# A change to a kernel

A Trainium2 kernel in raw Bass. Each change is traced through the code before it is run; then its result is given, and at the end why.

## The inputs

From the reference program:

~~~python
kernel_name = 'mk_decoder_preln_d1_seqx_r4_24f6f0'
~~~

The reference program's inputs, by name, type and shape:

~~~text
x: float32 [2, 1024, 256]
ctx_1024: float32 [2, 77, 256]
L0_attn_qkv_w: float32 [256, 768]
L0_attn_qkv_b: float32 [768]
L0_attn_out_w: float32 [256, 256]
L0_attn_out_b: float32 [256]
L0_attn_g_attn: float32 [256]
L0_attn_b_attn: float32 [256]
L0_attn_g1: float32 [256]
L0_attn_b1: float32 [256]
L0_attn_g2: float32 [256]
L0_attn_b2: float32 [256]
L0_attn_w_ctx: float32 [256, 256]
L0_attn_w_x: float32 [256, 256]
L0_attn_b_inl: float32 [256]
L0_attn_ff_w1: float32 [256, 1024]
L0_attn_ff_b1: float32 [1024]
L0_attn_ff_w2: float32 [1024, 256]
L0_attn_ff_b2: float32 [256]
L0_xattn_Wq: float32 [256, 256]
L0_xattn_bq: float32 [256]
L0_xattn_Wk: float32 [256, 256]
L0_xattn_bk: float32 [256]
L0_xattn_Wv: float32 [256, 256]
L0_xattn_bv: float32 [256]
L0_xattn_Wo: float32 [256, 256]
L0_xattn_bo: float32 [256]
L0_ffn_W_in: float32 [2040, 256]
L0_ffn_b_in: float32 [2040]
L0_ffn_W_out: float32 [256, 2040]
~~~

## The kernel

This version passes the check below. Parts that the changes do not touch are left out, as marked.

~~~python
from contextlib import ExitStack
import concourse.bass as bass
from concourse import mybir
F32 = mybir.dt.float32
F32R = mybir.dt.float32r
BF16 = mybir.dt.bfloat16
ALU = mybir.AluOpType
ACT = mybir.ActivationFunctionType
AX_X = mybir.AxisListType.X
P = 128
BATCH, SEQ, D = 2, 1024, 256
TOK = BATCH * SEQ
KT = D // P
CH = 512
NCH = TOK // CH
TPC = CH // P
HEADS, HD = 16, 16
CTX = 77
CTXP = 78
FF = 1024
FT = FF // P
NITER, DT = 8, 0.1
TREES, DEPTH = 8, 7
NODES = 2 ** (DEPTH + 1) - 1
INNER = 2 ** DEPTH - 1
LEAVES = NODES - INNER
EPS = 1e-5
SCALE = HD ** -0.5
R2 = 3 * HD
LOW = -1e30
VEC = {}
# ... lines 32 to 35 left out
NVEC = sum(n for _, n in VEC.values())
HT = P // HD
QUADS = HT // 4
ITS = KT * BATCH
def layer(nc, a, out_t):
    q3, xq3 = [nc.dram_tensor(n, (HT, 3, HD, KT * TOK), F32).ap() for n in ("q3", "xq3")]
    k3 = nc.dram_tensor("k3", (HT, 3, HD, KT * TOK), F32).ap()
    xk3 = nc.dram_tensor("xk3", (HT, 3, HD, KT * BATCH * CTXP), F32).ap()
    o3, xo3 = [nc.dram_tensor(n, (ITS, HT, 2, HD, SEQ), F32).ap() for n in ("o3", "xo3")]
    r3, xr3 = [nc.dram_tensor(n, (ITS, HT, SEQ), F32).ap() for n in ("r3", "xr3")]
    ctx = ExitStack()
    with ctx:
        def sb(name, shape, dt=F32, stack=ctx):
            return stack.enter_context(nc.sbuf_tensor(name, shape, dt))
        def sem(name):
            return ctx.enter_context(nc.semaphore(name))
        psum = ctx.enter_context(nc.psum_tensor("psum", [P, 8, CH], F32))
        pflat = psum[:].rearrange("p b n -> p (b n)")
        def bank(i, n=CH):
            return psum[:, i, 0:n]
        def dbank(i):
            return pflat[:, bass.ds(i * CH, CH)]
        def tok(t, k, c):
            return t[:, k, bass.ds(c * CH, CH)]
# ... lines 60 to 74 left out
        row_max = sb("row_max", [P, 32])
        neg_max = sb("neg_max", [32, P], F32R)
        def v_(name, i=0, rows=P):
            at = VEC[name][0] + i
            return vec[0:rows, at:at + 1]
# ... lines 80 to 89 left out
        den = sb("den", [P, KT, TOK], F32, s_self)
        prob = sb("prob", [P, 2, 2, 2, CH], F32, s_self)
        q2 = sb("q2", [P, 2, 2, SEQ], F32R, s_self)
        q1 = sb("q1", [P, 2, SEQ], F32R, s_self)
        k1 = sb("k1", [P, 2, 4, SEQ], F32R, s_self)
# ... lines 95 to 150 left out
        class Norm:
            mean, d_ready, sq, var, sd, rs, bc = [
                sem(f"ln_{s}") for s in ("mean", "d_ready", "sq", "var", "sd", "rs", "bc")]
            def __init__(self, at, src, ready, per, d, mean_bank, var_bank, gain=None):
                self.src, self.ready, self.per, self.d = src, ready, per, d
                self.mean_bank, self.var_bank, self.gain = mean_bank, var_bank, gain
                self.at = at * NCH
                self.out = sem(f"ln{at + 1}_out")
                if gain or at == 0:
                    self.scaled = sem(f"ln{at + 1}_scaled")
# ... lines 161 to 168 left out
        qk_st, xq_st = [[sem(f"{n}{half}") for half in range(2)] for n in ("qk_st", "xq_st")]
        xk_st, xk_in = sem("xk_st"), sem("xk_in")
        xq_ps, xq_hi_s, xq_free, xk_ps, xk_hi_s, xk_free, xv_ps, xv_done = [
            sem(n) for n in ("xq_ps", "xq_hi_s", "xq_free", "xk_ps", "xk_hi_s", "xk_free", "xv_ps", "xv_done")]
        attn_ready, op_ps, ctx_ready = sem("attn_ready"), sem("op_ps"), sem("ctx_ready")
        y_ready, z_ps, u_ready, a_ready, vel_ready = [
            sem(n) for n in ("y_ready", "z_ps", "u_ready", "a_ready", "vel_ready")]
        ff1_ps, gelu, ff2_ps, x3 = sem("ff1_ps"), sem("gelu"), sem("ff2_ps"), sem("x3")
        xattn_ready, xo_ps = sem("xattn_ready"), sem("xo_ps")
        lg_ps, silu_ready, dec_ready, cnt_ps, msk_ready, msk_used, tree_out = [
            sem(n) for n in ("lg_ps", "silu_ready", "dec_ready", "cnt_ps", "msk_ready", "msk_used", "tree_out")]
        class Attention:
            def __init__(self, name, steps, units, lead, causal, keys, width, scratch, bufs, recip_qd):
                self.steps, self.units, self.causal, self.keys, self.width = steps, units, causal, keys, width
                self.q3, self.o3, self.r3 = scratch
                (self.q1, self.k1, self.q2, self.k2, self.vq, self.prob, self.sums, self.recip, self.den,
                 self.out) = bufs
                self.recip_qd = recip_qd
                self.ld1, self.ld2, self.o_st, self.stage_free, self.num = [[sem(f"{name}_{s}{qd}") for qd in range(QUADS)]
                                                           for s in ("ld1", "ld2", "o_st", "stage_free", "num")]
                (self.s1_ps, self.s1_free, self.mx, self.mx_ps, self.neg, self.mrow, self.st_ps,
                 self.prob_ready, self.prob_masked, self.vq_ready, self.pv_ps, self.o_done,
                 self.sums_in, self.rec, self.rec_st, self.den_in) = [sem(f"{name}_{s}") for s in (
                    "s1_ps", "s1_free", "mx", "mx_ps", "neg", "mrow", "st_ps", "prob_ready", "prob_masked",
                    "vq_ready", "pv_ps", "o_done","sums_in", "rec", "rec_st", "den_in")]
                self.ld1_n = 16 * 5 if causal else 16
                self.ld2_n = 16 * 3 if causal else 16
                self.nsteps = len(self.steps)
                self.nunits = len(self.units)
                self.ndiag = sum(st[3] for st in self.steps)
                self.nbanks = 3 if self.nunits % 3 == 0 else 2
                todo = [(1, u) for u in range(lead, self.nunits)] + [(2, u) for u in range(lead)]
                cols = [self.units[u][3] + 64 for _, u in todo]
                size = [CH - st[2] + 64 for st in self.steps]
                self.plan, at = [[] for _ in steps], 0
                for s in range(self.nsteps):
                    while at < len(todo) and (s == self.nsteps - 1 or
                                              sum(cols[:at]) * sum(size) < sum(cols) * sum(size[:s + 1])):
                        self.plan[s].append(todo[at])
                        at += 1
                self.lead = lead
            def share(self, s, quarter):
                n = len(self.plan[s])
                return self.plan[s][n * quarter // 4:n * (quarter + 1) // 4]
        self_steps = [(c, kt, max(0, (kt - TPC * c) * P), kt >= TPC * c, kt == 0, kt == TPC * (c + 1) - 1)
                      for c in range(SEQ // CH) for kt in range(TPC * (c + 1))]
        self_units = [(h, i, kh * CH, min(CH, (i + 1) * P - kh * CH), i // TPC == kh)
                      for h in range(4) for i in range(SEQ // P) for kh in range(i // TPC + 1)]
        cross_steps = [(c, 0, 0, False, True, True) for c in range(SEQ // CH)]
        cross_units = [(h, i, 0, CTXP, False) for i in range(0, SEQ // P, 4) for h in range(4)]
        SA = Attention("sa", self_steps, self_units, 8, True, P, SEQ, (q3, o3, r3),
                       (q1, k1, q2, k2, vq, prob, sums, recip, den, nrm), 0)
        XA = Attention("xa", cross_steps, cross_units, 8, False, CTX, CTXP, (xq3, xo3, xr3),
                       (xq1, xk1, xq2, xk2, xvq, xprob, xsums, xrecip, xden, wide), 1)
        def chunk_pairs(eng, body):
            with eng.Fori(0, NCH // 2) as cc:
                for half in range(2):
                    body(2 * cc + half, half)
        def flat(t):
            return t[:].rearrange("p k t -> p (k t)")
        def over_iterations(eng, body, peel_first=False):
            if peel_first:
                for qd in range(QUADS):
                    body(0, qd, 2)
            with eng.Fori(int(peel_first), ITS - 1) as it:
                for qd in range(QUADS):
                    body(it, qd, 2)
            for qd in range(QUADS):
                body(ITS - 1, qd, QUADS - 1 - qd)
        def after(it, qd, d):
            return it + (qd + d) // QUADS, (qd + d) % QUADS
        def store_parts(sp, out3, part_hi, part_lo, m_of, half, at, done, r_lo):
            for r in range(3):
                part = part_lo if r == r_lo else part_hi
                sp.dma_start(out3[:, r, :, at], part[:, half, m_of, :]).then_inc(done, 16)
        def pack(eng, A, it, qd):
            eng.wait_ge(A.o_done, 2 * (2 * it + qd) + 3)
            eng.sem_inc(passed, 1)
            eng.dma_start(A.o3[bass.ds(it, 1), 4 * qd:4 * qd + 4].rearrange("o h s d n -> (o h s d) n"),
                          stage[:, qd, :]).then_inc(A.o_st[qd], 16)
            eng.wait_ge(A.o_st[qd], 16 * it + 16)
            eng.sem_inc(A.stage_free[qd], 1)
            eng.dma_start(flat(A.out)[64 * qd:64 * qd + 64, bass.ds(it * SEQ, SEQ)],
                          A.o3[bass.ds(it, 1), 4 * qd:4 * qd + 4, 0].rearrange("o h d n -> (o h) d n"))\
                .then_inc(A.num[qd], 16)
            if qd == QUADS - 1:
                eng.wait_ge(A.rec, it + 1)
                eng.sem_inc(passed, 1)
                eng.dma_start(A.sums[:], A.o3[bass.ds(it, 1), :, 1, 0].rearrange("o h (s n) -> (o h) s n", s=HD))\
                    .then_inc(A.sums_in, 16)
        def spread(eng, A, it):
            eng.wait_ge(A.rec, it + 2)
            eng.sem_inc(passed, 1)
            eng.dma_start(A.r3[bass.ds(it, 1)].rearrange("o h (s n) -> (o h s) n", s=HD), A.recip[:])\
                .then_inc(A.rec_st, 16)
            eng.wait_ge(A.rec_st, 16 * it + 48)
            eng.sem_inc(passed, 1)
            eng.dma_start(flat(A.den)[:, bass.ds(it * SEQ, SEQ)],
                          A.r3[bass.ds(it, 1)].rearrange("o h (u n) -> (o h) u n", u=1).to_broadcast([HT, HD, SEQ]))\
                .then_inc(A.den_in, 16)
        block = ctx.enter_context(nc.Block())
        @block.sync
        def _(sp):
# ... lines 272 to 282 left out
            def load_first(A, it, qd):
                sp.wait_ge(A.mx_ps, 2 * it + qd + 1)
                sp.sem_inc(passed, 1)
                sp.dma_start(A.q1[0:4 * HD, qd, :].bitcast(F32),
                             A.q3[4 * qd:4 * qd + 4, 0, :, bass.ds(it * SEQ, SEQ)].rearrange("h d t -> d h t"))\
                    .then_inc(A.ld1[qd], 16)
                if A.causal:
                    for h in range(4):
                        sp.dma_start(A.k1[h:4 * HD:4, qd, h, :].bitcast(F32),
                                     k3[4 * qd + h, 0, :, bass.ds(it * SEQ, SEQ)]).then_inc(A.ld1[qd], 16)
            def load_second(A, it, qd):
                sp.wait_ge(A.pv_ps, 2 * (2 * it + qd) + 2)
                sp.sem_inc(passed, 1)
                at = bass.ds(it * SEQ, SEQ)
                sp.dma_start(A.q2[0:2 * R2, qd, :, :].bitcast(F32),
                             A.q3[4 * qd:4 * qd + 4, :, :, at].rearrange("(p j) r d t -> (j r d) p t", p=2))\
                    .then_inc(A.ld2[qd], 16)
                if A.causal:
                    for j in range(2):
                        sp.dma_start(A.k2[R2 * j:R2 * j + R2, qd, :, j, :].bitcast(F32),
                                     k3[4 * qd + j:4 * qd + 4:2, :, :, at].rearrange("p r d t -> (r d) p t"))\
                            .then_inc(A.ld2[qd], 16)
            def load_max(A, it, qd):
                sp.wait_ge(A.neg, 2 * it + qd + 2)
                sp.sem_inc(passed, 1)
                sp.dma_start(A.q2[2 * R2:2 * R2 + 2, qd, :, :].bitcast(F32), neg_max[:].bitcast(F32))\
                    .then_inc(A.mrow, 16)
            def attention(A, packs):
                sp.sem_inc(A.mrow, 16)
                load_first(A, 0, 0)
                load_second(A, 0, 0)
                load_first(A, 0, 1)
                load_max(A, 0, 0)
                def quad(it, qd, more):
                    first = isinstance(it, int) and it == 0
                    if more == 2:
                        load_first(A, *after(it, qd, 2))
                    if more >= 1:
                        load_second(A, *after(it, qd, 1))
                    if packs and not (first and qd == 0):
                        pack(sp, A, *after(it, qd, -1))
                    if qd == 1 and not first:
                        spread(sp, A, it - 1)
                    if more >= 1:
                        load_max(A, *after(it, qd, 1))
                over_iterations(sp, quad, True)
                if packs:
                    pack(sp, A, ITS - 1, QUADS - 1)
                spread(sp, A, ITS - 1)
            for half in range(2):
                sp.wait_ge(qk_st[half], 16 * 12 * (NCH // 2 + 1))
            sp.wait_ge(consts, 1)
            attention(SA, True)
            sp.wait_ge(attn_ready, NCH)
            for t, n in ((wff1, "wff1"), (wff2, "wff2"), (wx4, "wx4"), (win, "win"), (ctx_t, "ctxT"),
                         (wout_in[0:INNER], "wout_in"), (wout_leaf, "wout_leaf"), (sel_f[0:INNER], "sel"),
                         (xvbias, "xvbias")):
                sp.dma_start(t[:] if t in (wff1, wff2, wx4, win, ctx_t, wout_leaf, xvbias) else t, a[n])\
                    .then_inc(w_late, 16)
            sp.wait_ge(res2, 2 * NCH)
            sp.dma_start(x0[:], a["xT"]).then_inc(x0_in, 16)
            with sp.Fori(0, NCH // 2) as cc:
                for half in range(2):
                    c = 2 * cc + half
                    for m in range(KT):
                        sp.wait_ge(xq_free, 2 * c + m + 1)
                        sp.sem_inc(passed, 1)
                        store_parts(sp, xq3, xpart_hi, xpart_lo, m, half, bass.ds(c * CH + m * TOK, CH),
                                    xq_st[half], 2)
            sp.wait_ge(xk_free, KT)
            for m in range(KT):
                for r in range(3):
                    part = xk_lo if r == 1 else xk_hi
                    sp.dma_start(xk3[:, r, :, m * BATCH * CTXP:(m + 1) * BATCH * CTXP], part[:, m, :])\
                        .then_inc(xk_st, 16)
            sp.wait_ge(consts, 3)
            sp.wait_ge(xk_st, 16 * 3 * KT)
            for qd in range(QUADS):
                for h in range(4):
                    sp.dma_start(xk1[h:4 * HD:4, qd, h, :].bitcast(F32), xk3[4 * qd + h, 0]).then_inc(xk_in, 16)
                for j in range(2):
                    sp.dma_start(xk2_all[R2 * j:R2 * j + R2, qd, :, j, :].bitcast(F32),
                                 xk3[4 * qd + j:4 * qd + 4:2].rearrange("p r d t -> (r d) p t")).then_inc(xk_in, 16)
            for half in range(2):
                sp.wait_ge(xq_st[half], 16 * 6 * (NCH // 2 + 1))
            attention(XA, False)
            with sp.Fori(0, NCH) as c:
                sp.wait_ge(tree_out, 2 * c + 2 + 2)
                sp.dma_start(out_t[:, :, bass.ds(c * CH, CH)], res[:, :, bass.ds(c * CH, CH)]).then_inc(out_st, 16)
            sp.wait_ge(out_st, 16 * NCH)
        @block.gpsimd
        def _(pool):
            def preset(q1, k1, q2, k2, vq, sums, nth):
                pool.memset(k1[:].bitcast(F32), 0.0)
                pool.memset(q1[:].bitcast(F32), 0.0)
                pool.memset(k2[:].bitcast(F32), 0.0)
                pool.memset(vq[:], 1.0)
                pool.memset(sums[:], 1.0).then_inc(zeros_set, 1)
# ... lines 381 to 384 left out
                for j in range(2):
                    row = k2[2 * R2:2 * R2 + 2, :, :, j, :].rearrange("r b p n -> r (b p) n")
                    pool.tensor_scalar(row, row.bitcast(F32), ident[2 * R2:2 * R2 + 2, 2 * R2 + j:2 * R2 + j + 1],
                                       None, ALU.mult).then_inc(ones_set, 1)
                pool.wait_ge(ones_set, 3 * nth)
                pool.sem_inc(consts, 1)
# ... lines 391 to 394 left out
            preset(q1, k1, q2, k2, vq, sums, 1)
            def attention(A, vals, ready):
                def copy_values(it, qd):
                    pool.wait_ge(A.pv_ps, 2 * (2 * it + qd) + 2)
                    if A.causal:
                        src = vals[:, bass.ds(it, 1), :, 64 * qd:64 * qd + 64]\
                            .rearrange("p o t (h d) -> p (o t) h d", h=4)
                    else:
                        src = vals[0:A.keys, bass.ds(it, 1), 64 * qd:64 * qd + 64]\
                            .rearrange("p o (h d) -> p o h d", h=4)
                    if not A.causal:
                        pool.tensor_copy(A.k2[:, qd], xk2_all[:, qd, :, :, bass.ds(it * CTXP, CTXP)].bitcast(F32))
                    pool.tensor_copy(A.vq[0:A.keys, qd, :, :, 0:HD], src).then_inc(A.vq_ready, 1)
                pool.wait_ge(*ready)
                copy_values(0, 0)
                def quad(it, qd, more):
                    n = 2 * it + qd
                    first = isinstance(it, int) and it == 0
                    if more >= 1:
                        copy_values(*after(it, qd, 1))
                    if not A.causal and not (first and qd == 0):
                        pack(pool, A, *after(it, qd, -1))
                    for s, (c, kt, q0, diag, first, last) in enumerate(A.steps):
                        if not diag:
                            continue
                        for p in range(2):
                            pool.wait_ge(A.prob_ready, 2 * (n * A.nsteps + s) + p + 3)
                            pool.sem_inc(passed, 1)
                            blk = A.prob[:, s % 2, p, :, q0:q0 + P]
                            pool.affine_select(out=blk, in_=blk, compare_op=ALU.is_ge, fill=0.0, base=0,
                                               pattern=[[0, 2], [1, P]], channel_multiplier=-1)\
                                .then_inc(A.prob_masked, 1)
                over_iterations(pool, quad, not A.causal)
                if not A.causal:
                    pack(pool, A, ITS - 1, QUADS - 1)
            attention(SA, values, (v_done, 16))
            pool.wait_ge(w_out3, 48)
            pool.wait_ge(attn_ready, NCH)
            pool.tensor_scalar(wx01[:], w3[:, :, 2 * D:3 * D], DT * DT, None, ALU.mult).then_inc(wx01_ready, 1)
            pool.memset(vel[:], 0.0).then_inc(scan_init, 1)
            for u in range(2 * NCH):
# ... lines 436 to 453 left out
            preset(xq1, xk1, xq2, xk2_all, xvq, xsums, 2)
            pool.wait_ge(xk_in, 16 * 6 * QUADS)
            attention(XA, xvals, (xv_done, 2))
        @block.scalar
        def _(act):
# ... lines 459 to 462 left out
            def squares(L):
                def chunk(c, half):
                    act.wait_ge(L.d_ready, 2 * (L.at + c) + 2)
                    act.wait_ge(L.var, L.at + c + 1)
                    act.activation(square[:, :, half * CH:(half + 1) * CH], L.d[:, :, bass.ds(c * CH, CH)],
                                   ACT.Square).then_inc(L.sq, 1)
                chunk_pairs(act, chunk)
            def deviation(L):
                def chunk(c, half):
                    act.wait_ge(L.var, L.at + c + 3)
                    act.wait_ge(L.rs, L.at + c + 1)
                    act.activation(sd[:, half, 0, :], dbank(L.var_bank(c))[:, 0:TPC], ACT.Sqrt, bias=v_("eps"))\
                        .then_inc(L.sd, 1)
                chunk_pairs(act, chunk)
            def add_bias(L):
                with act.Fori(0, NCH) as c:
                    for k in range(KT):
                        act.wait_ge(L.scaled, 2 * c + k + 1)
                        act.activation(tok(nrm, k, c), tok(nrm, k, c), ACT.Identity, bias=v_(L.gain[1], k))\
                            .then_inc(L.out, 1)
            squares(ln1)
            def both_deviations(c, half):
                act.wait_ge(ln1.var, c + 3)
                act.wait_ge(ln1.rs, c + 1)
                act.activation(sd[:, half, 0, :], dbank(ln1.var_bank(c))[:, 0:TPC], ACT.Sqrt, bias=v_("eps"))\
                    .then_inc(ln1.sd, 1)
                act.wait_ge(v2, c + 1)
                act.activation(sd[:, half, 1, :], sd[:, half, 1, :], ACT.Sqrt, bias=v_("eps")).then_inc(sd2, 1)
# ... lines 491 to 499 left out
            with act.Fori(0, NCH // 2) as cc:
                for half in range(2):
                    act.wait_ge(qk_st[half], 16 * 12 * cc + 16 * 12)
                    for m in range(4):
                        act.wait_ge(qk_ps, 4 * (2 * cc + half) + m + 1)
                        act.activation(part_hi[:, half, m, :].bitcast(F32R), bank(m), ACT.Identity,
                                       bias=v_("bqk", m)).then_inc(qk_hi, 1)
            def attention(A):
                act.sem_inc(A.prob_ready, 2)
                act.sem_inc(A.o_done, 1)
                for qd in range(QUADS):
                    act.sem_inc(A.stage_free[qd], 1)
                def quad(it, qd, more):
                    n = 2 * it + qd
                    for s, (c, kt, q0, diag, first, last) in enumerate(A.steps):
                        g = n * A.nsteps + s
                        for p in range(2):
                            act.wait_ge(A.st_ps, 2 * g + p + 1)
                            act.activation(A.prob[0:A.keys, s % 2, p, :, q0:CH],
                                           psum[0:A.keys, 2 * p:2 * p + 2, q0:CH], ACT.Exp, scale=SCALE)\
                                .then_inc(A.prob_ready, 1)
                        if s > 0 and A.steps[s - 1][5]:
                            read_out(it, qd, A.steps[s - 1][0])
                    read_out(it, qd, A.steps[-1][0])
                def read_out(it, qd, c):
                    n = 2 * it + qd
                    act.wait_ge(A.pv_ps, 2 * n + c + 1 + 4)
                    act.wait_ge(A.stage_free[qd], it + 1)
                    act.activation(stage[:, qd, c * CH:(c + 1) * CH], bank(4), ACT.Copy).then_inc(A.o_done, 1)
                over_iterations(act, quad)
            attention(SA)
            act.wait_ge(v_ps, 8)
            for i, n in enumerate(("wo", "wctx", "wx")):
                act.dma_start(w3[:, :, i * D:(i + 1) * D], a[n]).then_inc(w_out3, 16)
            act.wait_ge(attn_ready, NCH)
            with act.Fori(0, NCH) as c:
                for m in range(KT):
# ... lines 537 to 560 left out
            with act.Fori(0, NCH // 2) as cc:
                for half in range(2):
                    c = 2 * cc + half
                    act.wait_ge(xq_st[half], 16 * 6 * cc + 16 * 6)
                    for m in range(KT):
                        act.wait_ge(xq_ps, 2 * c + m + 1)
# ... lines 567 to 587 left out
        def _(dve):
            dve.sem_inc(qk_free, 4)
            dve.wait_ge(c_in, 64)
            def center(L):
                with dve.Fori(0, NCH) as c:
                    dve.wait_ge(L.mean, L.at + c + 1)
                    for k in range(KT):
                        dve.tensor_tensor(tok(L.d, k, c), tok(L.src, k, c), dbank(L.mean_bank(c)), ALU.subtract)\
                            .then_inc(L.d_ready, 1)
            def scale(L):
                def invert(c, half):
                    dve.wait_ge(L.sd, L.at + c + 1)
                    dve.wait_ge(L.bc, L.at + c + 1)
                    dve.reciprocal(rs[:, half, 0, :], sd[:, half, 0, :]).then_inc(L.rs, 1)
                chunk_pairs(dve, invert)
                with dve.Fori(0, NCH) as c:
                    dve.wait_ge(L.bc, L.at + c + 3)
                    r = dbank(L.var_bank(c))
                    for k in range(KT):
                        if L.gain:
                            dve.scalar_tensor_tensor(tok(nrm, k, c), tok(L.d, k, c), v_(L.gain[0], k), r,
                                                     ALU.mult, ALU.mult).then_inc(L.scaled, 1)
                        else:
                            dve.tensor_tensor(tok(nrm, k, c), tok(L.d, k, c), r, ALU.mult).then_inc(L.out, 1)
            center(ln1)
            dve.sem_inc(ln1.rs, 2)
            def invert_both(c, half):
                r, r2 = rs[:, half, 0, :], rs[:, half, 1, :]
                dve.wait_ge(ln1.sd, c + 1)
                dve.wait_ge(ln1.bc, c + 1)
                dve.reciprocal(r, sd[:, half, 0, :]).then_inc(xl_ready, 1)
                dve.wait_ge(xl_ready, c + 1)
                dve.tensor_tensor(r2, r, r, ALU.mult).then_inc(r1sq, 1)
                dve.wait_ge(r1sq, c + 1)
                dve.tensor_tensor(sd[:, half, 1, :], r2, dbank(ln1.var_bank(c))[:, 0:TPC], ALU.mult).then_inc(v2, 1)
                dve.wait_ge(sd2, c + 1)
                dve.reciprocal(r2, sd[:, half, 1, :]).then_inc(ln1.rs, 1)
            chunk_pairs(dve, invert_both)
            with dve.Fori(0, NCH) as c:
# ... lines 627 to 631 left out
                for k in range(KT):
                    dve.scalar_tensor_tensor(tok(nrm, k, c), tok(res, k, c), v_("g_attn", k), dbank(ln1.mean_bank(c)),
                                             ALU.mult, ALU.mult).then_inc(ln1.scaled, 1)
            with dve.Fori(0, NCH // 2) as cc:
                for half in range(2):
                    c = 2 * cc + half
                    dve.wait_ge(qk_st[half], 16 * 12 * cc + 16 * 12)
                    for m in range(4):
                        dve.wait_ge(qk_hi, 4 * c + m + 1)
                        dve.scalar_tensor_tensor(part_lo[:, half, m, :].bitcast(F32R), bank(m), v_("bqk", m),
                                                 part_hi[:, half, m, :], ALU.add, ALU.subtract).then_inc(qk_free, 1)
            dve.wait_ge(w_in3, 32)
            for u in range(8):
                dve.wait_ge(v_ps, u + 1)
                for t in range(2):
                    b, tt = u // 4, 2 * (u % 4) + t
                    dve.tensor_tensor(values[:, b::2, tt, :],
                                      psum[:, 4 + u % 4, t * D:(t + 1) * D].rearrange("p (k f) -> p k f", k=KT),
                                      vbias[:].rearrange("p (k f) -> p k f", k=KT), ALU.add).then_inc(v_done, 1)
            def attention(A):
                dve.sem_inc(A.s1_free, A.nbanks)
                dve.sem_inc(A.neg, 1)
                dve.sem_inc(A.rec_st, 32)
                if A.causal:
                    dve.sem_inc(A.sums_in, 16)
                dve.wait_ge(consts, 1 if A.causal else 3)
                def maximum(it, qd, u):
                    n = 2 * it + qd
                    h, i, k0, nk, diag = A.units[u]
                    row = 16 * (h % 2) + 8 * (h // 2) + i
                    dve.wait_ge(A.s1_ps, n * A.nunits + u + 1)
                    if A.causal and u == 0 and not (isinstance(n, int) and n == 0):
                        dve.wait_ge(A.mx, n)
                    if A.causal:
                        at = 2 * row + k0 // CH
                        dve.tensor_reduce(part_max[:, at:at + 1], psum[:, 5 + u % A.nbanks, 0:nk], AX_X, ALU.max)\
                            .then_inc(A.s1_free, 1)
                    else:
                        dve.tensor_reduce(row_max[:, row:row + 4],
                                          psum[:, 5 + u % A.nbanks, 0:4 * nk].rearrange("p (i k) -> p i k", i=4), AX_X, ALU.max)\
                            .then_inc(A.s1_free, 1)
                def gather(it, qd):
                    n = 2 * it + qd
                    if A.causal:
                        dve.wait_ge(A.s1_free, (n + 1) * A.nunits + A.nbanks)
                        dve.wait_ge(A.mx_ps, n + 2)
                        dve.tensor_reduce(row_max[:], part_max[:].rearrange("p (r h) -> p r h", h=2), AX_X, ALU.max)\
                            .then_inc(A.mx, 1)
                def negate(it, qd):
                    n = 2 * it + qd
                    dve.wait_ge(A.mx_ps, n + 1 + 2)
                    dve.wait_ge(A.mrow, 16 * n + 16)
                    dve.tensor_scalar(neg_max[:], psum[0:32, 7, 0:P], -1.0, None, ALU.mult).then_inc(A.neg, 1)
                def invert(it):
                    if A.causal:
                        dve.wait_ge(A.sums_in, 16 * it + 16)
                    elif not (isinstance(it, int) and it == 0):
                        dve.wait_ge(A.sums_in, 16 * it)
                    dve.wait_ge(A.rec_st, 16 * it + 16)
                    dve.reciprocal(A.recip[:], A.sums[:]).then_inc(A.rec, 1)
                for u in range(A.nunits):
                    maximum(0, 0, u)
# ... lines 694 to 699 left out
                def quad(it, qd, more):
                    todo = [(d, u) for step in A.plan for d, u in step]
                    if more == 0 and qd == A.recip_qd:
                        invert(it)
                    for k, (d, u) in enumerate(todo):
                        if d <= more:
                            maximum(*after(it, qd, d), u)
                        if k == len(todo) // 2 and qd == A.recip_qd and more:
                            invert(it)
                        if (d, u) == (1, A.nunits - 1) and more:
                            gather(*after(it, qd, 1))
                        if (d, u) == (2, 1) and A.causal and more:
                            negate(*after(it, qd, 1))
                    if not A.causal and more == 2:
                        negate(*after(it, qd, 2))
                over_iterations(dve, quad, not A.causal)
                invert(ITS)
            def normalize(A, ready):
                for qd in range(QUADS):
                    dve.wait_ge(A.num[qd], 16 * ITS)
                dve.wait_ge(A.den_in, 16 * ITS)
                with dve.Fori(0, NCH) as c:
                    num, den = A.out[:, :, bass.ds(c * CH, CH)], A.den[:, :, bass.ds(c * CH, CH)]
                    dve.tensor_tensor(num, num, den, ALU.mult).then_inc(ready, 1)
            attention(SA)
            normalize(SA, attn_ready)
            with dve.Fori(0, NCH) as c:
                for m in range(KT):
                    dve.wait_ge(ctx_ready, 2 * c + m + 1)
                    dve.tensor_tensor(tok(res, m, c), tok(attn_o, m, c), tok(res, m, c), ALU.add).then_inc(res1, 1)
            center(ln2)
            scale(ln2)
            dve.wait_ge(scan_init, 1)
            with dve.Fori(0, NITER) as s:
                for u in range(2 * NCH):
                    at = slice((u // 2) * CH, (u // 2 + 1) * CH)
                    dve.wait_ge(u_ready, 8 * s + u + 1)
                    dve.wait_ge(y_ready, 8 * s + u + 1)
                    dve.scalar_tensor_tensor(act_u[:, u % 2, at], nrm[:, u % 2, at], -DT * DT, act_u[:, u % 2, at],
                                             ALU.mult, ALU.add).then_inc(a_ready, 1)
                    dve.wait_ge(a_ready, 8 * s + u + 1)
                    dve.scalar_tensor_tensor(vel[:, u % 2, at], vel[:, u % 2, at], 1 - DT, act_u[:, u % 2, at],
                                             ALU.mult, ALU.add).then_inc(vel_ready, 1)
            with dve.Fori(0, NCH) as c:
                for m in range(KT):
                    dve.wait_ge(y_ready, 2 * NCH * NITER + 2 * c + m + 1)
                    dve.scalar_tensor_tensor(tok(res, m, c), tok(nrm, m, c), DT * DT, tok(res, m, c),
                                             ALU.mult, ALU.add).then_inc(res2, 1)
            center(ln3)
            scale(ln3)
# ... lines 750 to 759 left out
            with dve.Fori(0, NCH // 2) as cc:
                for half in range(2):
                    c = 2 * cc + half
                    dve.wait_ge(xq_st[half], 16 * 6 * cc + 16 * 6)
                    for m in range(KT):
                        dve.wait_ge(xq_hi_s, 2 * c + m + 1)
                        dve.scalar_tensor_tensor(xpart_lo[:, half, m, :].bitcast(F32R), dbank(2 * c + m),
                                                 v_("xbq", m), xpart_hi[:, half, m, :], ALU.add, ALU.subtract)\
                            .then_inc(xq_free, 1)
            for m in range(KT):
                dve.wait_ge(xk_hi_s, m + 1)
                dve.scalar_tensor_tensor(xk_lo[:, m, :].bitcast(F32R), bank(m, BATCH * CTXP), v_("xbk", m),
                                         xk_hi[:, m, :], ALU.add, ALU.subtract).then_inc(xk_free, 1)
            for b in range(BATCH):
                dve.wait_ge(xv_ps, b + 1)
                dve.tensor_tensor(xvals[0:CTX, b::2, :], bank(2 + b, D)[0:CTX].rearrange("p (k f) -> p k f", k=KT),
                                  xvbias[0:CTX, :].rearrange("p (k f) -> p k f", k=KT), ALU.add).then_inc(xv_done, 1)
            attention(XA)
            normalize(XA, xattn_ready)
            with dve.Fori(0, NCH) as c:
                for m in range(KT):
                    dve.wait_ge(xo_ps, 2 * c + m + 1)
                    dve.scalar_tensor_tensor(tok(res, m, c), dbank(2 * c + m), v_("xbo", m), tok(res, m, c),
                                             ALU.add, ALU.add).then_inc(res5, 1)
            center(ln5)
            scale(ln5)
            dve.sem_inc(dec_ready, 2)
            dve.sem_inc(msk_ready, 4)
            dve.sem_inc(tree_out, 2)
            with dve.Fori(0, NCH) as c:
                for st in range(TREES + 1):
# ... lines 791 to 796 left out
                    if st >= 1:
# ... lines 798 to 800 left out
                        for half, rows in enumerate((INNER, LEAVES)):
                            dve.wait_ge(cnt_ps, 2 * g + half + 1 + 4)
                            dve.wait_ge(silu_ready, 2 * g + half + 1 + 4)
                            dve.scalar_tensor_tensor(masked[0:rows, t % 2, half, :], bank(4 + half)[0:rows],
                                                     v_("right", half, rows), silu[0:rows, t % 2, half, :],
                                                     ALU.is_equal, ALU.mult).then_inc(msk_ready, 1)
                dve.wait_ge(msk_used, TREES * (c + 1) + 2)
                for m in range(KT):
                    dve.tensor_tensor(tok(res, m, c), bank(6 + m), tok(res, m, c), ALU.add).then_inc(tree_out, 1)
        @block.tensor
        def _(pe):
            pe.wait_ge(c_in, 64)
            def mean(L):
                with pe.Fori(0, NCH) as c:
                    pe.wait_ge(L.ready, L.per * (c + 1))
                    for k in range(KT):
                        mm = pe.matmul(dbank(L.mean_bank(c)), mean_w[:], tok(L.src, k, c), start=k == 0, stop=k == 1)
                    mm.then_inc(L.mean, 1)
            def variance(L, n=1):
                def sums(c, half):
                    pe.wait_ge(L.sq, L.at + c + 1)
                    for t in range(TPC):
                        for k in range(KT):
                            at = half * CH + t * P
                            mm = pe.matmul(dbank(L.var_bank(c))[:, t:t + 1], square[:, k, at:at + P], mean_w[:, 0:1],
                                           start=k == 0, stop=k == 1)
                    mm.then_inc(L.var, 1)
                def spread_out(c, half):
                    pe.wait_ge(L.rs, L.at + c + 3)
                    for i in range(n):
                        bank_of = (L.var_bank, L.mean_bank)[i]
                        for t in range(TPC):
                            mm = pe.matmul(dbank(bank_of(c))[:, t * P:(t + 1) * P],
                                           rs[:, half, i, t:t + 1].to_broadcast([P, P]), ident[:],
                                           start=True, stop=True)
                    mm.then_inc(L.bc, 1)
# ... lines 837 to 864 left out
            def attention(A):
                pe.sem_inc(A.mx_ps, 2)
                pe.sem_inc(A.pv_ps, 4)
                def unit(it, qd, u):
                    n = 2 * it + qd
                    h, i, k0, nk, diag = A.units[u]
                    if u == 0:
                        pe.wait_ge(A.ld1[qd], A.ld1_n * (it + 1))
                    pe.wait_ge(A.s1_free, n * A.nunits + u + 1)
                    if A.nbanks == 3 and u == 2:
                        pe.wait_ge(A.neg, n + 1)
                    if A.causal:
                        mm = pe.matmul(psum[:, 5 + u % A.nbanks, 0:nk], A.q1[:, qd, i * P:(i + 1) * P],
                                       A.k1[:, qd, h, k0:k0 + nk], start=True, stop=not diag)
                        if diag:
                            mm = pe.matmul(psum[:, 5 + u % A.nbanks, nk - P:nk], ident_b[:], causal_b[:], start=False, stop=True)
                    else:
                        pe.sem_inc(passed, 1)
                        for ii in range(4):
                            mm = pe.matmul(psum[:, 5 + u % A.nbanks, ii * nk:(ii + 1) * nk],
                                           A.q1[:, qd, (i + ii) * P:(i + ii + 1) * P],
                                           A.k1[:, qd, h, bass.ds(it * nk, nk)], start=True, stop=True)
                    mm.then_inc(A.s1_ps, 1)
                def turn(it, qd):
                    n = 2 * it + qd
                    if A.causal:
                        pe.wait_ge(A.mx, n + 1)
                    else:
                        pe.wait_ge(A.s1_free, (n + 1) * A.nunits + A.nbanks)
                    pe.wait_ge(A.neg, n + 1)
                    pe.transpose(psum[0:32, 7, 0:P], row_max[:], ident[:]).then_inc(A.mx_ps, 1)
                def scores(it, qd, s, p):
                    n = 2 * it + qd
                    c, kt, q0, diag, first, last = A.steps[s]
                    g = n * A.nsteps + s
                    pe.wait_ge(A.prob_ready, 2 * g + p + 1)
                    for j in range(2):
                        mm = pe.matmul(psum[0:A.keys, 2 * p + j, q0:CH],
                                       A.k2[:, qd, p, j, kt * P:kt * P + A.keys],
                                       A.q2[:, qd, p, c * CH + q0:(c + 1) * CH], start=True, stop=True)
                    mm.then_inc(A.st_ps, 1)
                def weigh(it, qd, s):
# ... lines 907 to 909 left out
                    if first:
                        pe.wait_ge(A.o_done, 2 * n + c + 1)
                    if diag:
                        k = sum(st[3] for st in A.steps[:s + 1])
# ... lines 914 to 918 left out
                    if last:
                        mm.then_inc(A.pv_ps, 1)
                for u in range(A.nunits):
                    unit(0, 0, u)
# ... lines 923 to 927 left out
                def ahead(it, qd, units, more):
                    for d, u in units:
                        if d <= more:
                            unit(*after(it, qd, d), u)
                        if (d, u) == (2, 1) and A.causal and more:
                            turn(*after(it, qd, 1))
                def quad(it, qd, more):
                    n = 2 * it + qd
                    pe.wait_ge(A.ld2[qd], A.ld2_n * (it + 1))
                    pe.wait_ge(A.mrow, 16 * (n + 1) + 16)
                    pe.wait_ge(A.vq_ready, n + 1)
                    for s in range(A.nsteps):
                        scores(it, qd, s, 0)
                        ahead(it, qd, A.share(s, 0), more)
                        scores(it, qd, s, 1)
                        ahead(it, qd, A.share(s, 1), more)
                        if s > 0:
                            weigh(it, qd, s - 1)
                        ahead(it, qd, A.share(s, 2) + A.share(s, 3), more)
                    weigh(it, qd, A.nsteps - 1)
                    if not A.causal and more == 2:
                        turn(*after(it, qd, 2))
# ... lines 950 to 953 left out
            attention(SA)
            def project(w, at, src, ready, per, done):
                with pe.Fori(0, NCH) as c:
                    pe.wait_ge(ready, per * (c + 1))
                    for m in range(KT):
                        for k in range(KT):
                            mm = pe.matmul(dbank(2 * c + m), w[:, k, at + m * P:at + (m + 1) * P], tok(src, k, c),
                                           start=k == 0, stop=k == 1)
                        mm.then_inc(done, 1)
# ... lines 963 to 1038 left out
            with pe.Fori(0, NCH) as c:
                for st in range(TREES + 2):
# ... lines 1041 to 1051 left out
                    if 1 <= st <= TREES:
                        g = c * TREES + st - 1
                        pe.wait_ge(dec_ready, g + 1 + 2)
                        for half, (at, rows) in enumerate(((0, INNER), (INNER, LEAVES))):
                            pe.wait_ge(msk_ready, 2 * g + half + 1 + 2)
                            pe.matmul(bank(4 + half)[0:rows], sel[0:INNER, at:at + rows],
                                      decide[0:INNER, (st - 1) % 2, :], start=True, stop=True).then_inc(cnt_ps, 1)
                    if st >= 2:
                        t = st - 2
# ... lines 1061 to 1071 left out
INS = ["xT", "vec", "ident", "causal", "mean_w", "wqkv", "vbias", "wo", "wctx", "wx", "wff1", "wff2", "wx4", "win",
       "wout_in", "wout_leaf", "sel", "ctxT", "xvbias"]
def kernel(**inp):
# ... lines 1075 to 1078 left out
    def tiles(w):
        return w.reshape(-1, P, w.shape[1]).transpose(1, 0, 2)
    def cols(v):
        return v.reshape(-1, P).T
    A, X, T = "L0_attn_", "L0_xattn_", "L0_ffn_"
# ... lines 1084 to 1106 left out
    arrays = {
# ... lines 1108 to 1113 left out
        "vbias": np.tile(qkv_b[None, 2 * D:], (P, 1)),
# ... lines 1115 to 1119 left out
        "sel": turn, "ctxT": tiles(context.T), "xvbias": np.tile(f[X + "bv"][None], (P, 1)),
# ... lines 1121 to 1123 left out
    for n in INS:
        arr = np.ascontiguousarray(arrays[n])
        feed[f"in_{n}"] = arr
        aps[n] = nc.dram_tensor(f"in_{n}", arr.shape, mybir.dt.from_np(arr.dtype), kind="ExternalInput").ap()
    out = nc.dram_tensor("out_t", (P, KT, TOK), F32, kind="ExternalOutput").ap()
# ... lines 1129 to 1132 left out
~~~

## The check

Each version is built for the chip and then run in the instruction-level simulator with its race detector on. The run must end, and the outputs must be finite and agree with the reference within bounds. A version can fail by a data race, a semaphore race, a deadlock, NaN or inf, wrong values, a read of memory that it has not written, or a refusal by the build. The simulator fills memory that was never written with NaN and refuses most reads of bytes that still belong to an earlier tile.

## Change 1, to the kernel above

~~~diff
--- before.py
+++ after.py
@@ -215,7 +215,7 @@
         self_units = [(h, i, kh * CH, min(CH, (i + 1) * P - kh * CH), i // TPC == kh)
                       for h in range(4) for i in range(SEQ // P) for kh in range(i // TPC + 1)]
         cross_steps = [(c, 0, 0, False, True, True) for c in range(SEQ // CH)]
-        cross_units = [(h, i, 0, CTXP, False) for i in range(0, SEQ // P, 4) for h in range(4)]
+        cross_units = [(0, i, 0, 4 * CTXP, False) for i in range(SEQ // P)]
         SA = Attention("sa", self_steps, self_units, 8, True, P, SEQ, (q3, o3, r3),
                        (q1, k1, q2, k2, vq, prob, sums, recip, den, nrm), 0)
         XA = Attention("xa", cross_steps, cross_units, 8, False, CTX, CTXP, (xq3, xo3, xr3),
@@ -307,12 +307,16 @@
                 sp.sem_inc(passed, 1)
                 sp.dma_start(A.q2[2 * R2:2 * R2 + 2, qd, :, :].bitcast(F32), neg_max[:].bitcast(F32))\
                     .then_inc(A.mrow, 16)
-            def attention(A, packs):
+            def attention(A, packs, stored, per):
                 sp.sem_inc(A.mrow, 16)
+                for half in range(2):
+                    sp.wait_ge(stored[half], 2 * per)
                 load_first(A, 0, 0)
                 load_second(A, 0, 0)
                 load_first(A, 0, 1)
                 load_max(A, 0, 0)
+                for half in range(2):
+                    sp.wait_ge(stored[half], (NCH // 2 + 1) * per)
                 def quad(it, qd, more):
                     first = isinstance(it, int) and it == 0
                     if more == 2:
@@ -329,10 +333,8 @@
                 if packs:
                     pack(sp, A, ITS - 1, QUADS - 1)
                 spread(sp, A, ITS - 1)
-            for half in range(2):
-                sp.wait_ge(qk_st[half], 16 * 12 * (NCH // 2 + 1))
             sp.wait_ge(consts, 1)
-            attention(SA, True)
+            attention(SA, True, qk_st, 16 * 12)
             sp.wait_ge(attn_ready, NCH)
             for t, n in ((wff1, "wff1"), (wff2, "wff2"), (wx4, "wx4"), (win, "win"), (ctx_t, "ctxT"),
                          (wout_in[0:INNER], "wout_in"), (wout_leaf, "wout_leaf"), (sel_f[0:INNER], "sel"),
@@ -363,9 +365,7 @@
                 for j in range(2):
                     sp.dma_start(xk2_all[R2 * j:R2 * j + R2, qd, :, j, :].bitcast(F32),
                                  xk3[4 * qd + j:4 * qd + 4:2].rearrange("p r d t -> (r d) p t")).then_inc(xk_in, 16)
-            for half in range(2):
-                sp.wait_ge(xq_st[half], 16 * 6 * (NCH // 2 + 1))
-            attention(XA, False)
+            attention(XA, False, xq_st, 16 * 6)
             with sp.Fori(0, NCH) as c:
                 sp.wait_ge(tree_out, 2 * c + 2 + 2)
                 sp.dma_start(out_t[:, :, bass.ds(c * CH, CH)], res[:, :, bass.ds(c * CH, CH)]).then_inc(out_st, 16)
@@ -648,7 +648,7 @@
                     dve.tensor_tensor(values[:, b::2, tt, :],
                                       psum[:, 4 + u % 4, t * D:(t + 1) * D].rearrange("p (k f) -> p k f", k=KT),
                                       vbias[:].rearrange("p (k f) -> p k f", k=KT), ALU.add).then_inc(v_done, 1)
-            def attention(A):
+            def attention(A, ready):
                 dve.sem_inc(A.s1_free, A.nbanks)
                 dve.sem_inc(A.neg, 1)
                 dve.sem_inc(A.rec_st, 32)
@@ -667,9 +667,9 @@
                         dve.tensor_reduce(part_max[:, at:at + 1], psum[:, 5 + u % A.nbanks, 0:nk], AX_X, ALU.max)\
                             .then_inc(A.s1_free, 1)
                     else:
-                        dve.tensor_reduce(row_max[:, row:row + 4],
-                                          psum[:, 5 + u % A.nbanks, 0:4 * nk].rearrange("p (i k) -> p i k", i=4), AX_X, ALU.max)\
-                            .then_inc(A.s1_free, 1)
+                        dve.tensor_reduce(row_max[:].rearrange("q (j p i) -> q p j i", j=2, p=2)[:, :, :, i],
+                                          psum[:, 5 + u % A.nbanks, 0:nk].rearrange("q (p j k) -> q p j k", p=2, j=2),
+                                          AX_X, ALU.max).then_inc(A.s1_free, 1)
                 def gather(it, qd):
                     n = 2 * it + qd
                     if A.causal:
@@ -713,16 +713,17 @@
                     if not A.causal and more == 2:
                         negate(*after(it, qd, 2))
                 over_iterations(dve, quad, not A.causal)
+                def normalize(its, chunks):
+                    for qd in range(QUADS):
+                        dve.wait_ge(A.num[qd], 16 * its)
+                    dve.wait_ge(A.den_in, 16 * its)
+                    for c in chunks:
+                        num, den = A.out[:, :, c * CH:(c + 1) * CH], A.den[:, :, c * CH:(c + 1) * CH]
+                        dve.tensor_tensor(num, num, den, ALU.mult).then_inc(ready, 1)
+                normalize(ITS - 1, range(NCH // BATCH))
                 invert(ITS)
-            def normalize(A, ready):
-                for qd in range(QUADS):
-                    dve.wait_ge(A.num[qd], 16 * ITS)
-                dve.wait_ge(A.den_in, 16 * ITS)
-                with dve.Fori(0, NCH) as c:
-                    num, den = A.out[:, :, bass.ds(c * CH, CH)], A.den[:, :, bass.ds(c * CH, CH)]
-                    dve.tensor_tensor(num, num, den, ALU.mult).then_inc(ready, 1)
-            attention(SA)
-            normalize(SA, attn_ready)
+                normalize(ITS, range(NCH // BATCH, NCH))
+            attention(SA, attn_ready)
             with dve.Fori(0, NCH) as c:
                 for m in range(KT):
                     dve.wait_ge(ctx_ready, 2 * c + m + 1)
@@ -774,8 +775,7 @@
                 dve.wait_ge(xv_ps, b + 1)
                 dve.tensor_tensor(xvals[0:CTX, b::2, :], bank(2 + b, D)[0:CTX].rearrange("p (k f) -> p k f", k=KT),
                                   xvbias[0:CTX, :].rearrange("p (k f) -> p k f", k=KT), ALU.add).then_inc(xv_done, 1)
-            attention(XA)
-            normalize(XA, xattn_ready)
+            attention(XA, xattn_ready)
             with dve.Fori(0, NCH) as c:
                 for m in range(KT):
                     dve.wait_ge(xo_ps, 2 * c + m + 1)
@@ -880,10 +880,9 @@
                             mm = pe.matmul(psum[:, 5 + u % A.nbanks, nk - P:nk], ident_b[:], causal_b[:], start=False, stop=True)
                     else:
                         pe.sem_inc(passed, 1)
-                        for ii in range(4):
-                            mm = pe.matmul(psum[:, 5 + u % A.nbanks, ii * nk:(ii + 1) * nk],
-                                           A.q1[:, qd, (i + ii) * P:(i + ii + 1) * P],
-                                           A.k1[:, qd, h, bass.ds(it * nk, nk)], start=True, stop=True)
+                        mm = pe.matmul(psum[:, 5 + u % A.nbanks, 0:nk].rearrange("q (h k) -> q h k", h=4),
+                                       A.q1[:, qd, i * P:(i + 1) * P], A.k1[:, qd, :, bass.ds(it * CTXP, CTXP)],
+                                       start=True, stop=True)
                     mm.then_inc(A.s1_ps, 1)
                 def turn(it, qd):
                     n = 2 * it + qd
~~~

### Trace

1. The diff in order.
- `cross_units`: was 2 `i` × 4 `h` units of width 78, now 8 units `(0, i, 0, 312, False)`.
- SP `attention`: takes `stored, per`. It waits `2 * per` before the first loads and `3 * per` after `load_max(A, 0, 0)`; the full waits before each call go.
- DVE `maximum`, cross branch: writes four strided `row_max` columns from 312 columns of bank 5 or 6.
- DVE `normalize`: moves into `attention` and splits into chunks 0,1 before `invert(ITS)` and chunks 2,3 after it. It touches `A.num`, `A.den_in`, `A.out`, `A.den` and `ready`.
- PE `unit`, cross branch: one matmul over four heads replaces four matmuls over four query tiles.

2. Unit counts. The old list had 8 entries and so has the new one, so `nunits` = 8, `nbanks` = 2 and `lead` = 8. `todo` is `(2,0)..(2,7)` in both versions. Every `cols` entry is equal, so the plan is unchanged. `s1_ps` and `s1_free` still take 8 increments a quad, and `turn` waits 8(n+1)+2. The counts close.

3. PE operands. The moving operand is `A.k1[:, qd, :, bass.ds(it * CTXP, CTXP)]`, shape [rows, 4, 78], for 312 streamed columns. The output is 312 fp32 = 1248 bytes, inside one 2 KiB bank. Head h was loaded at partitions `h:4*HD:4` of slot h, and the preset zeroes the rest, so slot h contracts only with head h's rows of `q1`. Load `"h d t -> d h t"` gives the same interleave. The last query tile is i=7, columns 896..1023. Legal and equal in value to the old form.

4. `row_max` indices. The old row was 16*(h%2)+8*(h//2)+i. The new view `(j p i)` has address 16j+8p+i, and the PSUM view `(p j k)` gives h=2p+j. Head 1 has p=0, j=1 and address 16+i; head 2 has p=1, j=0 and address 8+i. Both agree with the old formula. Across i=0..7 all 32 columns are written before `turn`. The reduction has 4 outputs per partition, and VectorE reads one PSUM input. Closed.

5. Early SP loads, DRAM side. `qk_st[half]` is first waited at 192 for cc=0, so it holds a preset 192. Chunk cc=0 adds 12 DMAs × 16 = 192, giving 384 = `2 * per`. Can cc=1 stores help reach 384 early? DVE writes the cc=1 low parts only after `qk_st[half] >= 384`, and the stores follow that work. The printed gates prevent mixing. Iteration 0 reads columns 0..1023 of the k=0 block, chunks 0 and 1, one from each half. The remaining stores cover chunks 2 and 3. For XA the numbers are 96, then 192, then 288, with the same shape. The DRAM reads are ordered.

6. Early SP loads, SBUF side. Could `q1`, `q2`, `k1`, or a `prob` write by ACT in quad 0, overlap `part_hi`/`part_lo` while the last stores still read them? The allocations of the part buffers are in lines left out. `consts` is still waited before the SA loads. No verdict can rest on this.

7. Initial credits. `load_first(0,0)` waits `mx_ps` 1 and `load_first(0,1)` waits 2 against a credit of 2; `load_second` waits `pv_ps` 2 against 4. `load_max` waits `neg` 2, reached after PE's first turn and DVE's negate, as before. No cycle is added by the later full wait, since the stores were already issued.

8. Which iterations feed the early normalisation? Iteration columns are `it * SEQ` in a flat [k, token] view. Iterations 0 and 2 are batch 0 of k=0 and k=1, and 1 and 3 are batch 1. Chunks 0,1 over both k need iterations 0 and 2; iteration 3 writes k=1 tokens 1024..2047. The ranges are disjoint, provided iteration 2 has landed.

9. `den_in` at 48. The iteration 3 `den` DMA is in `spread(A, 3)`, behind `rec >= 5`. The fifth reciprocal is `invert(ITS)`, now after the early normalisation on DVE. Only iterations 0..2 can have incremented, so 48 means all three landed. `spread(2)` needs `rec` 4 from `invert(3)`, which precedes the wait, so no deadlock.

10. `num[qd]` at 48. The increments come from `pack`:
`eng.wait_ge(A.o_st[qd], 16 * it + 16)`, then the DMA into `A.out` `.then_inc(A.num[qd], 16)`.
Does anything hold iteration 3's `num[0]` DMA until iteration 2's has completed, or until DVE passes its wait? `o_st[0]` counts only the stage-to-`o3` DMAs. `o_done`, `stage_free` and `rec` say nothing of `num`. No printed wait reads `num` before normalisation. In SA, SP in `quad(3,1)` even runs `pack(sp, A, 3, 0)` before `spread(sp, A, 2)`, so the fourth `num[0]` DMA is issued before the third `den` DMA that DVE also needs.

11. With numbers: iterations 0 and 1 give 32. Iteration 2's and iteration 3's DMAs each add 16, and the wait at 48 needs only 16 more. "DMA: Bandwidth & Descriptors" in the Trainium skill says completion is not FIFO per issuing engine, and that two DMAs in flight on one semaphore can fill each other's count. The old wait at 64 needed every increment and was immune. `num[1]` differs in that its last `pack` comes after `spread(2)`, but the DVE wait is still not ordered before it. In XA, Pool issues the packs.

12. Does the `sums` DMA help, since `invert(3)` waits for iteration 2's? It is issued after iteration 2's `num[1]`, but it increments `sums_in`, not `num`. In SA it closes neither semaphore.

13. PSUM after early readiness. XA chunks 0 and 1 project into banks 0..3 before iteration 3's packing is complete. PE has by then waited `prob_ready` for its last scores if the hidden `weigh` waits as expected; its head is left out. `read_out` uses bank 4, which chunk 2 reaches only after the `num` wait at 64. No printed fault.

14. Weighing: the unit rewrite is exact, and the early loads have a sound DRAM gate. The ranked fault is `dve.wait_ge(A.num[qd], 16 * its)` with its=3, a wait that iteration 2's or iteration 3's DMA can satisfy. In time the two DMAs are a whole quad pair apart, so values would probably be right; the missing order is what a race detector should report, first in SA. The forecast is a semaphore race, with some room for a pass if the detector accepts the spacing.

Verdict before the run: it fails with a semaphore race (chance of passing: 38 in 100).

### Result

The version failed with a semaphore race.

~~~text
SemaphoreRace: SP (I-442) increments semaphore 189:sa_num0 from 48 to 64 and is not ordered after DVE (I-3783)'s wait for it >= 48, which can be met by SP (I-236) (incremented it to 16), SP (I-398) (incremented it to 32), SP (I-398) (incremented it to 48) and also by SP (I-398) (incremented it to 32), SP (I-398) (incremented it to 48) and this update: on hardware the wait may pass after either.
~~~

## Trying a fix

Steps 10 and 11 found it: I-442 is `pack(sp, A, 3, 0)`, I-236 and I-398 are iterations 0 to 2, and I-3783 is DVE's wait at 48. The last `num` DMA must follow the first three completions; shared `pack` mends `num[1]` too.

~~~diff
--- before.py
+++ after.py
@@ -248,4 +248,6 @@
                           stage[:, qd, :]).then_inc(A.o_st[qd], 16)
             eng.wait_ge(A.o_st[qd], 16 * it + 16)
+            if isinstance(it, int) and it == ITS - 1:
+                eng.wait_ge(A.num[qd], 16 * it)
             eng.sem_inc(A.stage_free[qd], 1)
             eng.dma_start(flat(A.out)[64 * qd:64 * qd + 64, bass.ds(it * SEQ, SEQ)],
~~~

Both iteration 3 packs are outside the loop with a plain integer, so the new wait is at 48, met only by three DMAs already issued. The increment to 64 is then ordered after those that DVE counted. No count changes, and no deadlock appears, since nothing earlier needs the held DMA. The risk is a second fault in XA, whose early `xq1` and `xq2` loads and early projection rest on left-out allocations and gates. Chance of passing: 82 in 100.

The patched version passed the check.

The run confirms that the ordered fourth increment ends the race, in the simulator only; the patched version was not run on a chip. The patch cures the fault. It makes the issuing engine wait for iteration 2's `num` DMA of one `qd` to be counted before it issues iteration 3's. "must follow the first three completions" is too strict: following DVE's wait would also be safe. The forecast's XA risk rested on left-out lines.

## Why change 1 failed

An increment that a wait did not count is safe when ordered after the wait, or after the increments that it counted. The old wait at 64 needed all four.

The trace in hindsight. The forecast was right, by the reported cause, and steps 10 and 11 decided it. Recounted: `rec` reaches 4 after `invert(3)` and 5 after `invert(ITS)`, so `den_in` at 48 is exact, and the patched version keeps that wait. The message names only `sa_num0`; the same repair also reaches XA's packs through the shared `pack`. Step 6 left the part buffers open and step 13 leaned on the hidden head of `weigh`; the patched version keeps both arrangements, which clears them in the simulator only. The room for a pass in step 14 was unneeded: spacing orders nothing.

To carry over. When a wait for all of a semaphore's increments is lowered to a part of them, check that every increment beyond the part is ordered after the wait or after the increments that it counts; otherwise add one of these orders, or give the remaining increments their own semaphore.
